# A change to a kernel

A Trainium2 kernel in raw Bass. Each change is traced through the code before it is run; then its result is given, and at the end why.

## The inputs

From the reference program:

~~~python
kernel_name = 'mk_dlrm_tower_d1_rec_r8_62ba59'
~~~

The reference program's inputs, by name, type and shape:

~~~text
dense_ctx: float32 [512, 16]
ids: int32 [512, 32]
tbl_0: float32 [1250, 16]
tbl_1: float32 [125000, 16]
tbl_2: float32 [125000, 16]
tbl_3: float32 [1000, 16]
tbl_4: float32 [1000, 16]
tbl_5: float32 [12500, 16]
tbl_6: float32 [12500, 16]
tbl_7: float32 [1250, 16]
tbl_8: float32 [12500, 16]
tbl_9: float32 [12500, 16]
tbl_10: float32 [12500, 16]
tbl_11: float32 [12500, 16]
tbl_12: float32 [12500, 16]
tbl_13: float32 [125000, 16]
tbl_14: float32 [12500, 16]
tbl_15: float32 [1250, 16]
tbl_16: float32 [125000, 16]
tbl_17: float32 [12500, 16]
tbl_18: float32 [1250, 16]
tbl_19: float32 [1250, 16]
tbl_20: float32 [1000, 16]
tbl_21: float32 [125000, 16]
tbl_22: float32 [125000, 16]
tbl_23: float32 [12500, 16]
tbl_24: float32 [1000, 16]
tbl_25: float32 [1250, 16]
tbl_26: float32 [1000, 16]
tbl_27: float32 [12500, 16]
tbl_28: float32 [1250, 16]
tbl_29: float32 [1000, 16]
tbl_30: float32 [1250, 16]
tbl_31: float32 [12500, 16]
W_top1: float32 [208, 512]
b_top1: float32 [512]
W_top2: float32 [512, 256]
b_top2: float32 [256]
W_top3: float32 [256, 1]
L0_rec_W0: float32 [32, 32, 64]
L0_rec_W1: float32 [32, 64, 64]
L0_rec_W2: float32 [32, 64, 64]
~~~

## The kernel

This version passes the check below.

~~~python
from contextlib import ExitStack
import numpy as np
import concourse.bass as bass
from concourse import mybir
F32 = mybir.dt.float32
BF16 = mybir.dt.bfloat16
I32 = mybir.dt.int32
ALU = mybir.AluOpType
ACT = mybir.ActivationFunctionType
AX_X = mybir.AxisListType.X
B, M, D, H = 512, 32, 16, 64
P = 128
CH = 512
PAIR = 2 * CH
S = PAIR // D
DC = D // 2
NP = B // S
NR = NP // 2
FH = M // 2
OUT1, OUT2, NCTX = 512, 256, 16
T1 = 5
FLAT = T1 - 1
T2 = M * H // P
PARTS = 3
DMA_TILES = (3, 4, 5, 6, 7, 8, 9, 10, 11, 12, 13, 14, 15)
KEPT_TILES = tuple(t for t in range(T2) if t not in DMA_TILES)
ORDER2 = (3, 4, 6, 0, 5, 7, 9, 1, 8, 10, 12, 2, 11, 13, 14, 15)
ORDER3 = DMA_TILES + KEPT_TILES
POOL_TILES = {("L2", 0): (5, 8, 11), ("L3", 0): (5, 8, 11, 14, 0),
              ("L2", 1): (5, 8, 11), ("L3", 1): (5, 8, 11, 14, 0)}
DVE_SLOTS = 6
POOL_SLOTS = 4
BC_SLOTS = 3
GATHERS_FIRST = 11
PAD_AT, TURN_AT, HI_AT, REST_AT, MID_AT, LO_AT, KEEP_AT = 1, 3, 4, 7, 8, 9, 9
WARM_UPS = (14, 9, 12)
WARM_FROM = 6
AHEAD = (12, 13, 14)
TOWER2_AT, TOWER3_AT = (4, 7), 11
ADD_AT = 8
SUM3_AT = 4
def fill_order():
    order = []
    for j in range(2):
        order += [("bc", j, t) for t in ORDER2 if t in KEPT_TILES]
        order += [("rep", j + 1, 0)] + [("shift", j + 1, t) for t in range(FLAT)]
    return order + [("none", 2, 0)] * (-len(order) % BC_SLOTS)
FILLS = fill_order()
REAL_FILLS = [x for x in FILLS if x[0] != "none"]
FIRST_FILLS = 1 + FLAT
COPIES = [x for x in FILLS if x[0] in ("bc", "rep")]
PRODUCTS = [(layer, j, t) for j in range(2) for layer, order in (("L2", ORDER2), ("L3", ORDER3)) for t in order]
DVE_PRODUCTS = [x for x in PRODUCTS if x[2] not in POOL_TILES[x[:2]]]
POOL_PRODUCTS = [x for x in PRODUCTS if x[2] in POOL_TILES[x[:2]]]
assert len(AHEAD) == BC_SLOTS
assert len(DVE_PRODUCTS) % DVE_SLOTS == 0 and len(POOL_PRODUCTS) % POOL_SLOTS == 0
assert all(("L2", j, ORDER2[-1]) in DVE_PRODUCTS and ("L3", j, ORDER3[-1]) in DVE_PRODUCTS for j in range(2))
assert all(x in DVE_PRODUCTS for x in PRODUCTS if x[0] == "L2" and x[2] in KEPT_TILES)
def interaction_tower(nc, ids, starts, table, sel, ident, w0a, w0b, w1, w2, ctx_t,
                      wt1, bt1, wt2, bt2, wt3, x_dram, out):
    with ExitStack() as ctx:
        def sb(name, shape, dt=F32):
            return ctx.enter_context(nc.sbuf_tensor(name, shape, dt))
        def sem(name):
            return ctx.enter_context(nc.semaphore(name))
        idx = sb("idx", [P, FH], I32)
        starts_sb = sb("starts_sb", [P, FH], I32)
        rows = sb("rows", [P, FH], I32)
        emb = sb("emb", [P, 2, FH, D])
        emb_pad = sb("emb_pad", [P, DC, 2 * M])
        sel_sb = sb("sel_sb", [PARTS * M, sel.shape[1]], BF16)
        id_sb = sb("id_sb", [P, S])
        x_hi = sb("x_hi", [2 * M, CH], BF16)
        x_mid = sb("x_mid", [2 * M, CH], BF16)
        x_lo = sb("x_lo", [2 * M, CH], BF16)
        x_rest = sb("x_rest", [2 * M, CH])
        xp = sb("xp", [PARTS * M, 2, PAIR], BF16)
        x_rep = sb("x_rep", [P, PAIR])
        first_rest = sb("first_rest", [2 * M, PAIR])
        x_all = sb("x_all", [2 * M, CH])
        x_swap = sb("x_swap", [2 * M, CH])
        x_bc = sb("x_bc", [P, T2, PAIR])
        xk1 = sb("xk1", [P, PAIR])
        xk2 = sb("xk2", [P, PAIR])
        z1 = sb("z1", [P, T1, PAIR])
        z = sb("z", [P, DVE_SLOTS, PAIR])
        zp = sb("zp", [P, POOL_SLOTS, PAIR])
        relu = sb("relu", [P, 2, CH])
        sums = sb("sums", [P, 3, B])
        w0_sb = sb("w0_sb", [P, T1, H])
        w0b_sb = sb("w0b_sb", [P, FLAT, H])
        w1_sb = sb("w1_sb", [P, T2, H])
        w2_sb = sb("w2_sb", [P, T2, H])
        wt1a_sb = sb("wt1a_sb", [P, OUT1])
        wt1b_sb = sb("wt1b_sb", [H + NCTX, OUT1])
        wt1c_sb = sb("wt1c_sb", [P, OUT1])
        wt2_sb = sb("wt2_sb", [P, OUT1 // P, OUT2])
        wt3_sb = sb("wt3_sb", [P, OUT2 // P])
        bt1_sb = sb("bt1_sb", [P, OUT1 // P])
        bt2_sb = sb("bt2_sb", [P, OUT2 // P])
        h_a = sb("h_a", [P, B])
        h_b = sb("h_b", [H + NCTX, B])
        h1 = z1[:, 0:2, :].rearrange("p a (c b) -> p (a c) b", b=B)
        h2 = z1[:, 2, :].rearrange("p (c b) -> p c b", b=B)
        upper = z1[0:H, 3:5, :].rearrange("p a (c b) -> p (a c) b", b=B)[:, 0:3, :]
        y_sb = z1[0:1, 4, B:2 * B]
        assert PARTS == 3 and PAIR == 2 * CH
        acc = ctx.enter_context(nc.psum_tensor("acc", [P, 2, CH], F32))
        bc = ctx.enter_context(nc.psum_tensor("bc", [P, BC_SLOTS, PAIR], F32))
        s_idx = sem("idx_loaded")
        s_zero = sem("padding_zeroed")
        s_rows = sem("rows_numbered")
        s_padded = sem("rows_padded")
        s_go = sem("gathers_may_start")
        s_nearly = sem("all_but_last_of_first_rows_gathered")
        s_gathered = sem("rows_gathered")
        s_const = sem("x_constants_loaded")
        s_w = sem("layer_weights_loaded")
        s_wt = sem("tower_weights_loaded")
        s_w0 = sem("w0_folded")
        s_first_turned = sem("first_pair_turned")
        s_first_hi = sem("first_pair_hi_split")
        s_first_rest = sem("first_pair_rest_left")
        s_first_mid = sem("first_pair_mid_split")
        s_first_lo = sem("first_pair_lo_split")
        s_turned = sem("rows_turned")
        s_hi = sem("hi_split")
        s_rest = sem("rest_left")
        s_mid = sem("mid_split")
        s_lo = sem("lo_split")
        s_xp = [sem(f"parts_in_place_{j}") for j in range(2)]
        s_fill = sem("psum_filled")
        s_copy = sem("replica_copied")
        s_all = sem("x_all_ready")
        s_swap = sem("x_swapped")
        s_dram = sem("x_in_dram")
        s_xd = {t: sem(f"replica_{t}_loaded") for t in DMA_TILES}
        s_z1 = sem("layer1_products")
        s_z = sem("products_by_vector")
        s_zp = sem("products_by_gpsimd")
        s_used = sem("vector_products_used")
        s_zp_used = sem("gpsimd_products_used")
        s_layer1 = sem("layer1_accumulated")
        s_xk = {n: sem(f"xk{n}_ready") for n in (1, 2)}
        s_relu = {n: sem(f"relu{n}_ready") for n in (1, 2, 3)}
        s_sum = sem("dims_summed")
        s_upper = sem("upper_moved")
        s_h = sem("tower_input_ready")
        s_m1 = sem("tower1_accumulated")
        s_h1 = sem("tower1_ready")
        s_m2 = sem("tower2_accumulated")
        s_h2 = sem("tower2_ready")
        s_m3 = sem("tower3_accumulated")
        s_y = sem("y_ready")
        s_out = sem("out_written")
        block = ctx.enter_context(nc.Block())
        def filled(r, kind, j, t=0):
            return FIRST_FILLS + r * len(REAL_FILLS) + REAL_FILLS.index((kind, j, t)) + 1
        def gathered(p):
            return 16 * (WARM_FROM + FH * p)
        def relu3_read(r, j):
            return pair(r, j) + 1
        def stored(p):
            return 16 * 2 * (p + 1)
        def swapped(p):
            return 16 * 4 * (p + 1)
        def copied(r, kind, j, t=0):
            return 1 + r * len(COPIES) + COPIES.index((kind, j, t)) + 1
        def product(r, layer, j, t):
            return r * len(DVE_PRODUCTS) + DVE_PRODUCTS.index((layer, j, t)) + 1
        def pool_product(r, layer, j, t):
            return r * len(POOL_PRODUCTS) + POOL_PRODUCTS.index((layer, j, t)) + 1
        def product1(r, j, t):
            return T1 * (2 * r + j) + t + 1
        def parts(r):
            return 16 * 2 * PARTS * (r + 1)
        def used(r, layer, j, t):
            return DVE_SLOTS + product(r, layer, j, t)
        def pair(r, j):
            return 2 * r + j + 1
        tower_parts = (slice(0, B - S), slice(B - S, B))
        first_three = bc[0:PARTS * M, FILLS.index(("shift", 2, 1)) % BC_SLOTS, :]
        def chunk(c):
            return slice(c * CH, (c + 1) * CH)
        def tower1_psum(n):
            return bc[:, n // 2, (n % 2) * B:(n % 2 + 1) * B]
        def fill_slot(kind, j, t=0):
            return FILLS.index((kind, j, t)) % BC_SLOTS
        def product_slot(layer, j, t):
            return DVE_PRODUCTS.index((layer, j, t)) % DVE_SLOTS
        def pool_slot(layer, j, t):
            return POOL_PRODUCTS.index((layer, j, t)) % POOL_SLOTS
        def wait_replica(eng, r, layer, j, t):
            if t in DMA_TILES:
                eng.wait_ge(s_xd[t], 16 * 2 * pair(r, j))
            else:
                eng.wait_ge(s_copy, copied(r, "bc", j, t))
        @block.sync
        def _(sp):
            def load_indices(p):
                for g in range(2):
                    sp.dma_start(idx[g * S:(g + 1) * S, :],
                                 ids.rearrange("(p s) (g f) -> p g s f", s=S, g=2)[p, g]).then_inc(s_idx, 16)
            def place_part(n, j):
                for c in range(2):
                    sp.dma_start(xp[n * M:(n + 1) * M, j, chunk(c)],
                                 (x_hi, x_mid, x_lo)[n][c * M:(c + 1) * M, :]).then_inc(s_xp[j], 16)
            load_indices(0)
            sp.dma_start(starts_sb[:], starts).then_inc(s_idx, 16)
            sp.dma_start(sel_sb[:], sel).then_inc(s_const, 16)
            for g in range(2):
                sp.dma_start(id_sb[g * S:(g + 1) * S, :], ident).then_inc(s_const, 16)
            sp.dma_start(w0_sb[:], w0a).then_inc(s_w, 16)
            sp.dma_start(w0b_sb[:], w0b).then_inc(s_w, 16)
            sp.dma_start(w1_sb[:], w1.rearrange("m h k -> (m h) k").rearrange("(t p) k -> p t k", p=P)
                         ).then_inc(s_w, 16)
            sp.dma_start(w2_sb[:], w2.rearrange("m h k -> (m h) k").rearrange("(t p) k -> p t k", p=P)
                         ).then_inc(s_w, 16)
            sp.dma_start(wt1a_sb[:], wt1[0:P, :]).then_inc(s_wt, 16)
            sp.dma_start(wt1b_sb[:], wt1[P:P + H + NCTX, :]).then_inc(s_wt, 16)
            for q in range(2):
                sp.dma_start(wt1c_sb[q * H:(q + 1) * H, :], wt1[P:P + H, :]).then_inc(s_wt, 16)
            sp.dma_start(wt2_sb[:], wt2.rearrange("(t p) n -> p t n", p=P)).then_inc(s_wt, 16)
            sp.dma_start(wt3_sb[:], wt3).then_inc(s_wt, 16)
            sp.dma_start(bt1_sb[:], bt1).then_inc(s_wt, 16)
            sp.dma_start(bt2_sb[:], bt2).then_inc(s_wt, 16)
            sp.dma_start(h_b[H:H + NCTX, :], ctx_t).then_inc(s_wt, 16)
            def store_x(p):
                sp.wait_ge(s_all, p + 1)
                for c in range(2):
                    sp.dma_start(x_dram[p, :, chunk(c)], x_all[c * M:(c + 1) * M, :]).then_inc(s_dram, 16)
            def swap_halves():
                for q in range(0, 2 * M, M):
                    for to, of in ((q, q + M // 2), (q + M // 2, q)):
                        sp.dma_start(x_swap[to:to + M // 2, :], x_all[of:of + M // 2, :]).then_inc(s_swap, 16)
            def load_replicas(p, t):
                for q in range(2):
                    row = x_dram[p, 2 * t + q:2 * t + q + 1, :]
                    sp.dma_start(x_bc[q * H:(q + 1) * H, t, :], row.to_broadcast([H, PAIR])
                                 ).then_inc(s_xd[t], 16)
            sp.wait_ge(s_rows, 1)
            load_indices(1)
            store_x(0)
            swap_halves()
            sp.wait_ge(s_dram, stored(0))
            for t in DMA_TILES:
                load_replicas(0, t)
            def pass_(r, j, load, more):
                p = 2 * r + j
                if load:
                    sp.wait_ge(s_rows, p + 2)
                    load_indices(p + 2)
                if not more:
                    return
                for n, s_part in enumerate((s_hi, s_mid, s_lo)):
                    sp.wait_ge(s_part, p + 1)
                    place_part(n, 1 - j)
                store_x(p + 1)
                sp.wait_ge(s_dram, stored(p + 1))
                swap_halves()
                for t in DMA_TILES:
                    if ("L3", j, t) in DVE_PRODUCTS:
                        sp.wait_ge(s_z, product(r, "L3", j, t))
                    else:
                        sp.wait_ge(s_zp, pool_product(r, "L3", j, t))
                    load_replicas(p + 1, t)
            with sp.Fori(0, NR - 1) as r:
                for j in range(2):
                    pass_(r, j, True, True)
            pass_(NR - 1, 0, False, True)
            sp.wait_ge(s_y, 2)
            sp.dma_start(out.rearrange("b n -> n b"), y_sb).then_inc(s_out, 16)
            sp.wait_ge(s_out, 16)
        @block.gpsimd
        def _(pool):
            def number_rows(p):
                pool.wait_ge(s_idx, 16 * (2 * p + 3))
                nc.gpsimd.tensor_tensor(rows[:], idx[:], starts_sb[:], ALU.add).then_inc(s_rows, 1)
            def gather(j, first, last, s_done=s_gathered):
                for f in range(first, last):
                    nc.gpsimd.indirect_dma_start(
                        emb[:, j, f, :], None, table,
                        bass.IndirectOffsetOnAxis(rows[:, f:f + 1], axis=0)).then_inc(s_done, 16)
            def multiply(r, layer, j):
                xk, s_ready = (xk1, s_xk[1]) if layer == "L2" else (xk2, s_xk[2])
                pool.wait_ge(s_ready, 4 * pair(r, j))
                for which, _, t in [x for x in POOL_PRODUCTS if x[:2] == (layer, j)]:
                    wait_replica(pool, r, layer, j, t)
                    pool.wait_ge(s_zp_used, pool_product(r, layer, j, t))
                    nc.gpsimd.tensor_tensor(zp[:, pool_slot(layer, j, t), :], x_bc[:, t, :], xk[:],
                                            ALU.mult).then_inc(s_zp, 1)
            def pass_(r, j, more):
                multiply(r, "L2", j)
                if more:
                    p = 2 * r + j + 2
                    pool.wait_ge(s_gathered, gathered(p - 1))
                    number_rows(p)
                    pool.wait_ge(s_padded, 2 * (p - 1))
                    pool.wait_ge(s_rows, p + 1)
                    nc.gpsimd.sem_inc(s_go, 1)
                    gather(j, 0, GATHERS_FIRST)
                multiply(r, "L3", j)
                if more:
                    gather(j, GATHERS_FIRST, FH)
            number_rows(0)
            pool.wait_ge(s_rows, 1)
            gather(0, 0, FH - WARM_FROM, s_nearly)
            gather(0, FH - WARM_FROM, FH)
            pool.wait_ge(s_gathered, gathered(0))
            pool.wait_ge(s_nearly, 16 * (FH - WARM_FROM))
            number_rows(1)
            pool.wait_ge(s_rows, 2)
            gather(1, 0, FH)
            with pool.Fori(0, NR - 1) as r:
                for j in range(2):
                    pass_(r, j, True)
            for j in range(2):
                pass_(NR - 1, j, False)
        @block.scalar
        def _(act):
            def copy_bc(r, j, t):
                act.wait_ge(s_z, product(r, "L2", j, t))
                nc.scalar.activation(x_bc[:, t, :], bc[:, fill_slot("bc", j, t), :], ACT.Copy).then_inc(s_copy, 1)
            def copy_rep(r, j):
                act.wait_ge(s_fill, filled(r, "rep", j))
                nc.scalar.activation(x_rep[:], bc[:, fill_slot("rep", j), :], ACT.Copy).then_inc(s_copy, 1)
            def pad(j):
                padded = emb_pad[:].rearrange("p d (c g f) -> p g d c f", c=2, g=2)
                for g in range(2):
                    nc.scalar.activation(padded[g * S:(g + 1) * S, g, :, :, :],
                                         emb[g * S:(g + 1) * S, j, :, :].rearrange("p f (c d) -> p d c f", c=2),
                                         ACT.Copy).then_inc(s_padded, 1)
            def split_hi(n, at):
                act.wait_ge(s_turned, n)
                nc.scalar.activation(x_hi[:], acc[0:2 * M, at, :], ACT.Copy).then_inc(s_hi, 1)
            def keep_x(at):
                nc.scalar.activation(x_all[:], acc[0:2 * M, at, :], ACT.Copy).then_inc(s_all, 1)
            def split_mid(n):
                act.wait_ge(s_rest, n)
                nc.scalar.activation(x_mid[:], x_rest[:], ACT.Copy).then_inc(s_mid, 1)
            def evacuate(layer, at):
                if layer < 3:
                    xk = (xk1, xk2)[layer - 1]
                    for c in range(2):
                        for half in range(2):
                            nc.scalar.activation(xk[half * H:(half + 1) * H, c * CH:(c + 1) * CH],
                                                 acc[c * H:(c + 1) * H, at, :], ACT.Relu).then_inc(s_xk[layer], 1)
                nc.scalar.activation(relu[:, at, :], acc[:, at, :], ACT.Relu).then_inc(s_relu[layer], 1)
            def move_upper(part):
                act.wait_ge(s_sum, 3 * NP - 2 + part)
                cols, layers = tower_parts[part], slice(0, 3 - part)
                nc.scalar.activation(upper[:, layers, cols], sums[H:P, layers, cols], ACT.Copy).then_inc(s_upper, 1)
            def tower1(part):
                cols = tower_parts[part]
                for n in range(OUT1 // P):
                    act.wait_ge(s_m1, (OUT1 // P) * part + n + 1)
                    nc.scalar.activation(h1[:, n, cols], tower1_psum(n)[:, cols], ACT.Relu,
                                         bias=bt1_sb[:, n:n + 1]).then_inc(s_h1, 1)
            def tower2_and_3(part):
                cols = tower_parts[part]
                for n in range(OUT2 // P):
                    act.wait_ge(s_m2, (OUT2 // P) * part + n + 1)
                    nc.scalar.activation(h2[:, n, cols], bc[:, 2, n * B:(n + 1) * B][:, cols], ACT.Relu,
                                         bias=bt2_sb[:, n:n + 1]).then_inc(s_h2, 1)
                act.wait_ge(s_m3, part + 1)
                nc.scalar.activation(y_sb[:, cols], acc[0:1, 0, cols], ACT.Copy).then_inc(s_y, 1)
            def pass_(r, j, more, last=False):
                for n, t in enumerate(ORDER2):
                    if t in KEPT_TILES:
                        copy_bc(r, j, t)
                    if last and n == 7:
                        move_upper(0)
                    if more and n == PAD_AT:
                        act.wait_ge(s_gathered, gathered(2 * r + j + 1))
                        pad(1 - j)
                    if more and n == HI_AT:
                        split_hi(pair(r, j), 1 - j)
                    if more and n == MID_AT:
                        split_mid(pair(r, j))
                    if more and n == KEEP_AT:
                        act.wait_ge(s_rest, pair(r, j))
                        act.wait_ge(s_dram, stored(2 * r + j))
                        act.wait_ge(s_swap, swapped(2 * r + j))
                        keep_x(1 - j)
                if more:
                    copy_rep(r, j + 1)
                act.wait_ge(s_used, used(r, "L2", j, ORDER2[-1]))
                evacuate(2, j)
                if more:
                    act.wait_ge(s_layer1, 2 * pair(r, j + 1))
                    evacuate(1, 1 - j)
                if last:
                    act.wait_ge(s_wt, 16 * 9)
                    tower1(0)
                    move_upper(1)
                    tower2_and_3(0)
                act.wait_ge(s_used, used(r, "L3", j, ORDER3[-1]))
                evacuate(3, j)
            nc.scalar.sem_inc(s_relu[3], 1)
            act.wait_ge(s_zero, 1)
            act.wait_ge(s_nearly, 16 * (FH - WARM_FROM))
            act.wait_ge(s_gathered, gathered(0))
            pad(0)
            for c in range(2):
                act.wait_ge(s_first_turned, c + 1)
                nc.scalar.activation(xp[0:PARTS * M, 0, chunk(c)], first_three[:, chunk(c)], ACT.Copy
                                     ).then_inc(s_first_hi, 1)
            for c in range(2):
                act.wait_ge(s_first_rest, c + 1)
                nc.scalar.activation(xp[0:2 * M, 0, chunk(c)], first_rest[:, chunk(c)], ACT.Copy
                                     ).then_inc(s_first_mid, 1)
            for c in range(2):
                kept = nc.scalar.activation(x_all[c * M:(c + 1) * M, :], first_three[0:M, chunk(c)], ACT.Copy)
            kept.then_inc(s_all, 1)
            copy_rep(-1, 2)
            act.wait_ge(s_layer1, 2)
            evacuate(1, 0)
            with act.Fori(0, NR - 1) as r:
                for j in range(2):
                    pass_(r, j, True)
            pass_(NR - 1, 0, True)
            pass_(NR - 1, 1, False, True)
            tower1(1)
            tower2_and_3(1)
        @block.vector
        def _(dve):
            def subtract_hi(n, at):
                dve.wait_ge(s_hi, n)
                nc.vector.tensor_tensor(x_rest[:], acc[0:2 * M, at, :], x_hi[:], ALU.subtract).then_inc(s_rest, 1)
            def split_lo(n):
                dve.wait_ge(s_mid, n)
                nc.vector.tensor_tensor(x_lo[:], x_rest[:], x_mid[:], ALU.subtract).then_inc(s_lo, 1)
            def sum_dims(layer, n, j, p):
                dve.wait_ge(s_relu[layer], n)
                nc.vector.tensor_reduce(sums[:, layer - 1, bass.ts(p, S)],
                                        relu[:, j, :].rearrange("p (d b) -> p b d", b=S),
                                        AX_X, ALU.add).then_inc(s_sum, 1)
            def multiply1(r, j):
                dve.wait_ge(s_copy, copied(r, "rep", j))
                for t in range(FLAT):
                    dve.wait_ge(s_fill, filled(r, "shift", j, t))
                    nc.vector.tensor_tensor(z1[:, t, :], bc[:, fill_slot("shift", j, t), :], x_rep[:],
                                            ALU.mult).then_inc(s_z1, 1)
                dve.wait_ge(s_all, 2 * r + j + 1)
                dve.wait_ge(s_swap, swapped(2 * r + j))
                nc.vector.tensor_tensor(z1[0:2 * M, FLAT, 0:CH], x_all[:], x_swap[:], ALU.mult).then_inc(s_z1, 1)
            def multiply(r, layer, j, t):
                dve.wait_ge(s_used, product(r, layer, j, t))
                out_z = z[:, product_slot(layer, j, t), :]
                if layer == "L2" and t in KEPT_TILES:
                    dve.wait_ge(s_fill, filled(r, "bc", j, t))
                    x = bc[:, fill_slot("bc", j, t), :]
                else:
                    wait_replica(dve, r, layer, j, t)
                    x = x_bc[:, t, :]
                nc.vector.tensor_tensor(out_z, x, (xk1 if layer == "L2" else xk2)[:], ALU.mult).then_inc(s_z, 1)
            def add_chunks(part):
                dve.wait_ge(s_upper, part + 1)
                dve.wait_ge(s_sum, 3 * NP - 2 + part)
                cols = tower_parts[part]
                for n, dst in list(enumerate((h_a[0:H, cols], h_a[H:P, cols], h_b[0:H, cols])))[:3 - part]:
                    nc.vector.tensor_tensor(dst, sums[0:H, n, cols], upper[:, n, cols], ALU.add).then_inc(s_h, 1)
            def layer2(r, j, steps, turn=False):
                if 0 in steps:
                    dve.wait_ge(s_xk[1], 4 * pair(r, j))
                for n in steps:
                    if ("L2", j, ORDER2[n]) in DVE_PRODUCTS:
                        multiply(r, "L2", j, ORDER2[n])
                    if turn and n == REST_AT:
                        subtract_hi(pair(r, j), 1 - j)
                    if turn and n == LO_AT:
                        split_lo(pair(r, j))
            def layers1_and_3(r, j, more):
                if more:
                    multiply1(r, j + 1)
                dve.wait_ge(s_xk[2], 4 * pair(r, j))
                for n, t in enumerate(ORDER3):
                    if ("L3", j, t) in DVE_PRODUCTS:
                        multiply(r, "L3", j, t)
                    if n == 1:
                        sum_dims(2, pair(r, j), j, 2 * r + j)
                    if more and n == 4:
                        sum_dims(1, pair(r, j + 1), 1 - j, 2 * r + j + 1)
                    if not more and n == ADD_AT:
                        add_chunks(1)
            def round_(r, more):
                layer2(r, 0, range(SUM3_AT + 1, T2), True)
                layers1_and_3(r, 0, True)
                layer2(r, 1, range(SUM3_AT + 1))
                sum_dims(3, relu3_read(r, 0), 0, 2 * r)
                layer2(r, 1, range(SUM3_AT + 1, T2), more)
                if not more:
                    add_chunks(0)
                layers1_and_3(r, 1, more)
                if more:
                    layer2(r + 1, 0, range(SUM3_AT + 1))
                sum_dims(3, relu3_read(r, 1), 1, 2 * r + 1)
            nc.vector.memset(emb_pad[:], 0.0).then_inc(s_zero, 1)
            dve.wait_ge(s_w, 16 * 4)
            for q, rows, t in ((M, M, 0), (2 * M, 2 * M, 0), (0, M, 1)):
                w, wb = w0_sb[q:q + rows, t:FLAT, :], w0b_sb[q:q + rows, t:, :]
                nc.vector.tensor_tensor(w, w, wb, ALU.add).then_inc(s_w0, 1)
            for c in range(2):
                dve.wait_ge(s_first_hi, c + 1)
                nc.vector.tensor_tensor(first_rest[:, chunk(c)], first_three[0:2 * M, chunk(c)],
                                        xp[0:2 * M, 0, chunk(c)], ALU.subtract).then_inc(s_first_rest, 1)
            for c in range(2):
                dve.wait_ge(s_first_mid, c + 1)
                nc.vector.tensor_tensor(xp[0:M, 0, chunk(c)], first_rest[0:M, chunk(c)],
                                        xp[0:M, 0, chunk(c)], ALU.subtract).then_inc(s_first_lo, 1)
            multiply1(-1, 2)
            layer2(0, 0, range(SUM3_AT + 1))
            sum_dims(1, 1, 0, 0)
            with dve.Fori(0, NR - 1) as r:
                round_(r, True)
            round_(NR - 1, False)
        @block.tensor
        def _(pe):
            def keep_warm(times, unused):
                for _ in range(times):
                    nc.tensor.matmul(unused, sel_sb[:, 0:P], sel_sb[:, 0:CH], start=True, stop=True)
            def turn_first_pair():
                pe.wait_ge(s_padded, 2)
                for c in range(2):
                    for dd, part in np.ndindex(DC, PARTS):
                        q = c * DC + dd
                        mm = nc.tensor.matmul(first_three[part * M:(part + 1) * M, q * S:(q + 1) * S],
                                              emb_pad[:, dd, c * M:(c + 1) * M], id_sb[:], start=True, stop=True)
                    mm.then_inc(s_first_turned, 1)
            def turn(p, at):
                pe.wait_ge(s_padded, 2 * (p + 1))
                for dd in range(DC):
                    mm = nc.tensor.matmul(acc[0:2 * M, at, dd * S:(dd + 1) * S], emb_pad[:, dd, :],
                                          id_sb[:], start=True, stop=True)
                mm.then_inc(s_turned, 1)
            def replicate(slot, kind, j, t):
                n = {"rep": 0, "shift": 1 + t, "bc": 1 + FLAT + t}[kind]
                for c in range(2):
                    mm = nc.tensor.matmul(bc[:, slot, c * CH:(c + 1) * CH], sel_sb[:, n * P:(n + 1) * P],
                                          xp[:, j % 2, c * CH:(c + 1) * CH], start=True, stop=True)
                mm.then_inc(s_fill, 1)
            def fill(r, n):
                if FILLS[n % len(FILLS)][0] == "none":
                    return
                before = n - BC_SLOTS
                if FILLS[before][0] == "none":
                    before -= BC_SLOTS
                kind, j, t = FILLS[before]
                if kind in ("bc", "rep"):
                    pe.wait_ge(s_copy, copied(r, kind, j, t))
                if kind == "shift":
                    pe.wait_ge(s_z1, product1(r, j, t))
                kind, j, t = FILLS[n % len(FILLS)]
                if kind == "rep":
                    pe.wait_ge(s_xp[j % 2], parts(r))
                replicate(n % BC_SLOTS, kind, j, t)
            def fill_after(r, kind, j, t, more):
                n = FILLS.index((kind, j, t)) + BC_SLOTS
                if more or n < FILLS.index(("rep", 2, 0)):
                    fill(r, n)
            def accumulate(zt, w, at, first, last):
                for c in range(2):
                    mm = nc.tensor.matmul(acc[c * H:(c + 1) * H, at, :], w, zt[:, chunk(c)],
                                          start=first, stop=last)
                return mm
            def accumulate_flat(j):
                for c in range(2):
                    rows = slice(c * M, (c + 1) * M)
                    nc.tensor.matmul(acc[c * H:(c + 1) * H, j % 2, :], w0_sb[rows, FLAT, :],
                                     z1[rows, FLAT, 0:CH], start=False, stop=True).then_inc(s_layer1, 1)
            def layer23(r, layer, j, t, n):
                w = (w1_sb if layer == "L2" else w2_sb)[:, t, :]
                if (layer, j, t) in DVE_PRODUCTS:
                    pe.wait_ge(s_z, product(r, layer, j, t))
                    zt, s_done = z[:, product_slot(layer, j, t), :], s_used
                else:
                    pe.wait_ge(s_zp, pool_product(r, layer, j, t))
                    zt, s_done = zp[:, pool_slot(layer, j, t), :], s_zp_used
                accumulate(zt, w, j, n == 0, n == T2 - 1).then_inc(s_done, 1)
            def layer1(r, j, more):
                fill_after(r, "rep", j, 0, more)
                for t in range(FLAT):
                    pe.wait_ge(s_z1, product1(r, j, t))
                    accumulate(z1[:, t, :], w0_sb[:, t, :], j % 2, t == 0, False)
                    fill_after(r, "shift", j, t, more)
                pe.wait_ge(s_z1, product1(r, j, FLAT))
                accumulate_flat(j)
                if j == 2:
                    for n, (kind, _, _) in enumerate(FILLS):
                        if kind == "none":
                            fill(r, n + BC_SLOTS)
            def tower1(part):
                cols = tower_parts[part]
                below = slice(H if part else 0, H + NCTX)
                pe.wait_ge(s_h, 3 + 2 * part)
                for n in range(OUT1 // P):
                    dst = tower1_psum(n)[:, cols]
                    nc.tensor.matmul(dst, wt1a_sb[:, n * P:(n + 1) * P], h_a[:, cols], start=True, stop=False)
                    mm = nc.tensor.matmul(dst, wt1b_sb[below, n * P:(n + 1) * P], h_b[below, cols], start=False,
                                          stop=(part == 0))
                    if part == 0:
                        mm.then_inc(s_m1, 1)
            def tower1_last_pair():
                cols = tower_parts[1]
                pe.wait_ge(s_sum, 3 * NP)
                for n in range(OUT1 // P):
                    nc.tensor.matmul(tower1_psum(n)[:, cols], wt1c_sb[:, n * P:(n + 1) * P], sums[:, 2, cols],
                                     start=False, stop=True).then_inc(s_m1, 1)
            def tower2(part, n):
                cols = tower_parts[part]
                for c in range(OUT1 // P):
                    pe.wait_ge(s_h1, (OUT1 // P) * part + c + 1)
                    mm = nc.tensor.matmul(bc[:, 2, n * B:(n + 1) * B][:, cols], wt2_sb[:, c, n * P:(n + 1) * P],
                                          h1[:, c, cols], start=(c == 0), stop=(c == OUT1 // P - 1))
                mm.then_inc(s_m2, 1)
            def tower3(part):
                cols = tower_parts[part]
                for c in range(OUT2 // P):
                    pe.wait_ge(s_h2, (OUT2 // P) * part + c + 1)
                    mm = nc.tensor.matmul(acc[0:1, 0, cols], wt3_sb[:, c:c + 1], h2[:, c, cols],
                                          start=(c == 0), stop=(c == OUT2 // P - 1))
                mm.then_inc(s_m3, 1)
            def pass_(r, j, more, last=False):
                pe.wait_ge(s_relu[1], pair(r, j))
                for n, t in enumerate(ORDER2):
                    layer23(r, "L2", j, t, n)
                    if t in KEPT_TILES and FILLS[FILLS.index(("bc", j, t)) + BC_SLOTS][0] == "bc":
                        fill_after(r, "bc", j, t, more)
                    if n in AHEAD and (more or j == 0):
                        fill(r, FILLS.index(("rep", j + 1, 0)) + AHEAD.index(n))
                    if not last and n == TURN_AT:
                        pe.wait_ge(s_relu[3], relu3_read(r, j - 1))
                        turn(2 * r + j + 1, 1 - j)
                if not last:
                    pe.wait_ge(s_all, 2 * r + j + 2)
                    layer1(r, j + 1, more)
                if last:
                    pe.wait_ge(s_wt, 16 * 9)
                    pe.wait_ge(s_copy, copied(r, "bc", j, KEPT_TILES[-1]))
                    tower1(0)
                pe.wait_ge(s_relu[2], pair(r, j))
                for n, t in enumerate(ORDER3):
                    layer23(r, "L3", j, t, n)
                    if last and n in TOWER2_AT:
                        tower2(0, TOWER2_AT.index(n))
                    if last and n == TOWER3_AT:
                        tower3(0)
            pe.wait_ge(s_const, 16 * 3)
            pe.wait_ge(s_nearly, 16 * (FH - WARM_FROM))
            keep_warm(WARM_UPS[0], bc[:, 0, 0:CH])
            turn_first_pair()
            keep_warm(WARM_UPS[1], bc[:, 0, 0:CH])
            pe.wait_ge(s_first_lo, 2)
            for n, (kind, j, t) in enumerate(FILLS):
                if (kind, j) == ("rep", 2) or (kind, j) == ("shift", 2) and t < BC_SLOTS - 1:
                    if (kind, t) == ("shift", 1):
                        pe.wait_ge(s_all, 1)
                    mm = replicate(n % BC_SLOTS, kind, j, t)
            pe.wait_ge(s_w, 16 * 4)
            pe.wait_ge(s_w0, 3)
            nc.tensor.sem_inc(s_used, DVE_SLOTS)
            nc.tensor.sem_inc(s_zp_used, POOL_SLOTS)
            layer1(-1, 2, True)
            keep_warm(WARM_UPS[2], acc[:, 1, :])
            with pe.Fori(0, NR - 1) as r:
                for j in range(2):
                    pass_(r, j, True)
            pass_(NR - 1, 0, False)
            pass_(NR - 1, 1, False, True)
            tower1(1)
            tower1_last_pair()
            for n in range(OUT2 // P):
                tower2(1, n)
            tower3(1)
def selections():
    q = np.arange(P)
    rows = [q % M]
    rows += [(q % M + 4 * t + q // M) % M for t in range(FLAT)]
    rows += [2 * t + q // H for t in range(T2)]
    return np.concatenate([(np.arange(PARTS * M)[:, None] % M == r[None, :]) for r in rows], axis=1)
def kernel(**inputs):
    import ml_dtypes
    import concourse.bacc as bacc
    from concourse.bass_utils import run_bass_kernel_spmd
    nc = bacc.Bacc("TRN2", target_bir_lowering=False, num_devices=1)
    arrays = {}
    def give(name, a):
        a = np.ascontiguousarray(a)
        arrays[name] = a
        return nc.dram_tensor(name, a.shape, mybir.dt.from_np(a.dtype), kind="ExternalInput").ap()
    w0 = np.asarray(inputs["L0_rec_W0"])
    m = np.arange(M)
    shift = np.arange(M // 2 + 1)[:, None]
    direct = w0[m[None, :], (m[None, :] + shift) % M]
    mirror = w0[(m[None, :] + shift) % M, m[None, :]]
    tiled = [a[:16].reshape(4, P, H).transpose(1, 0, 2) for a in (direct, mirror)]
    last = direct[M // 2, np.arange(P) % M][:, None, :]
    starts = np.cumsum([0] + [inputs[f"tbl_{f}"].shape[0] for f in range(M - 1)]).astype(np.int32)
    args = [
        give("ids_dram", inputs["ids"]),
        give("starts_dram", np.repeat(starts.reshape(2, FH), S, axis=0)),
        give("table_dram", np.concatenate([inputs[f"tbl_{f}"] for f in range(M)], axis=0)),
        give("sel_dram", selections().astype(ml_dtypes.bfloat16)),
        give("ident_dram", np.eye(S, dtype=np.float32)),
        give("w0a_dram", np.concatenate([tiled[0], last], axis=1)),
        give("w0b_dram", tiled[1]),
        give("w1_dram", inputs["L0_rec_W1"]),
        give("w2_dram", inputs["L0_rec_W2"]),
        give("ctx_dram", np.asarray(inputs["dense_ctx"]).T),
        give("wt1_dram", inputs["W_top1"]),
        give("bt1_dram", np.asarray(inputs["b_top1"]).reshape(OUT1 // P, P).T),
        give("wt2_dram", inputs["W_top2"]),
        give("bt2_dram", np.asarray(inputs["b_top2"]).reshape(OUT2 // P, P).T),
        give("wt3_dram", np.asarray(inputs["W_top3"]).reshape(OUT2 // P, P).T),
    ]
    out = nc.dram_tensor("out_dram", (B, 1), F32, kind="ExternalOutput").ap()
    x_dram = nc.dram_tensor("x_dram", (NP, M, PAIR), F32).ap()
    interaction_tower(nc, *args, x_dram, out)
    return run_bass_kernel_spmd(nc, [arrays], core_ids=[0]).results[0]["out_dram"]
~~~

## The check

Each version is built for the chip and then run in the instruction-level simulator with its race detector on. The run must end, and the outputs must be finite and agree with the reference within bounds. A version can fail by a data race, a semaphore race, a deadlock, NaN or inf, wrong values, a read of memory that it has not written, or a refusal by the build. The simulator fills memory that was never written with NaN and refuses most reads of bytes that still belong to an earlier tile.

## Change 1, to the kernel above

~~~diff
--- before.py
+++ after.py
@@ -33,8 +33,8 @@
 BC_SLOTS = 3
 GATHERS_FIRST = 11
 PAD_AT, TURN_AT, HI_AT, REST_AT, MID_AT, LO_AT, KEEP_AT = 1, 3, 4, 7, 8, 9, 9
-WARM_UPS = (14, 9, 12)
-WARM_FROM = 6
+WARM_UPS = (19, 9, 12)
+WARM_FROM = 8
 AHEAD = (12, 13, 14)
 TOWER2_AT, TOWER3_AT = (4, 7), 11
 ADD_AT = 8
@@ -68,6 +68,7 @@
         rows = sb("rows", [P, FH], I32)
         emb = sb("emb", [P, 2, FH, D])
         emb_pad = sb("emb_pad", [P, DC, 2 * M])
+        unread = sb("unread", [P, 2])
         sel_sb = sb("sel_sb", [PARTS * M, sel.shape[1]], BF16)
         id_sb = sb("id_sb", [P, S])
         x_hi = sb("x_hi", [2 * M, CH], BF16)
@@ -398,6 +399,7 @@
                 evacuate(3, j)
             nc.scalar.sem_inc(s_relu[3], 1)
             act.wait_ge(s_zero, 1)
+            nc.scalar.activation(unread[:, 1:2], unread[:, 0:1], ACT.Copy)
             act.wait_ge(s_nearly, 16 * (FH - WARM_FROM))
             act.wait_ge(s_gathered, gathered(0))
             pad(0)
@@ -495,6 +497,7 @@
                 if more:
                     layer2(r + 1, 0, range(SUM3_AT + 1))
                 sum_dims(3, relu3_read(r, 1), 1, 2 * r + 1)
+            nc.vector.memset(unread[:], 0.0)
             nc.vector.memset(emb_pad[:], 0.0).then_inc(s_zero, 1)
             dve.wait_ge(s_w, 16 * 4)
             for q, rows, t in ((M, M, 0), (2 * M, 2 * M, 0), (0, M, 1)):
~~~

### Trace

1. The hunks, in order.
 - `WARM_UPS` goes from (14, 9, 12) to (19, 9, 12): five more matmuls in the first `keep_warm`, into `bc[:, 0, 0:CH]`.
 - `WARM_FROM` goes from 6 to 8: it moves `gathered(p)`, the `s_nearly` thresholds and the split of the first gather.
 - New SBUF buffer `unread`, [P, 2] fp32.
 - New ScalarE Copy from `unread[:, 0:1]` to `unread[:, 1:2]`, after the `s_zero` wait.
 - New VectorE memset of `unread`, ahead of the memset of `emb_pad`.

2. Gather counts before the loop. FH = 16. `gather(0, 0, FH - WARM_FROM, s_nearly)` issues columns 0..7, so `s_nearly` ends at 128. `gather(0, FH - WARM_FROM, FH)` issues columns 8..15, adding 128 to `s_gathered`. `gathered(0)` = 16 * 8 = 128. The three waiters on `s_nearly` (Pool, ScalarE, TensorE) all ask for 16 * (16 - 8) = 128. Every wait asks for the full total of the DMAs issued so far, which is what the Trainium skill's DMA page requires, since an intermediate value names no particular bytes.

3. Could gathers of the second group help to meet the wait for `gathered(0)`? Pool runs `pool.wait_ge(s_gathered, gathered(0))` and the `s_nearly` wait before `number_rows(1)` and `gather(1, 0, FH)`. No increment of the second group can come before 128 is reached. Closed by that wait.

4. Counts in the loop. `gather(1, 0, 16)` brings `s_gathered` to 128 + 256 = 384, and `gathered(1)` = 16 * 24 = 384. At r = 0, j = 0, p = 2: Pool waits for 384, then issues 11 + 5 gathers, reaching 640 = `gathered(2)`. At a middle trip, r = 1, j = 1, p = 5: it waits for `gathered(4)` = 16 * 72 = 1152, and the group ends at 1408 = `gathered(5)`. NP = 8, so the last group is p = 7: 16 * 120 = 1920, which ScalarE asks for at r = 3, j = 0 through `gathered(2 * r + j + 1)`. All agree.

5. Does reuse of `rows` or `idx` depend on the old split? `number_rows(1)` overwrites `rows` only after both semaphores have covered all 16 first gathers. Columns 0..7 are covered by `s_nearly`, 8..15 by `s_gathered`. ScalarE also waits for both before `pad(0)`. No column is lost.

6. Do the extra warm-ups touch live PSUM? FILLS has 3 + 5 entries for j = 0, 3 + 5 for j = 1, then two "none". `("shift", 2, 1)` is index 13, so `first_three` is slot 1. The warm-ups write slot 0, first chunk, a separate 2 KiB bank from slot 1. Nobody reads slot 0 before `replicate` refills it with `start=True`; `("shift", 2, 0)`, index 12, is the one placed there, later on the same TensorE queue. The operands `sel_sb[:, 0:P]` and `sel_sb[:, 0:CH]` are loaded under `s_const` >= 48. Five more independent groups of one matmul each change neither data nor semaphore.

7. Who writes `unread` before the Copy? `nc.vector.memset(unread[:], 0.0)` has no increment; the next memset carries `s_zero`. Can `s_zero` reach 1 while the first memset is unfinished? The Trainium skill states that VectorE's queue is strict FIFO, and its Vector page says the next op does not start until the pipe has emptied, though an op that is not held may start earlier. That page also warns that this drain does not make a same-engine read-after-write safe. Here the reader is on another engine, behind the completion of a later and much longer instruction: 512 elements against 2 per partition. The increment belongs to an engine instruction, not to a trailing nop. The first memset's writes precede it in the stream.

8. The Copy itself: input column 0, output column 1, both [128, 1] fp32 in SBUF, with disjoint bytes. Its output overwrites a column the memset wrote, ordered by the same wait. Nothing reads column 1 later, and nothing rewrites column 0. Its next ScalarE neighbours are waits and then `pad(0)`, on other buffers. The value is 0.0, so no NaN arises. A Copy is an ordinary ScalarE function.

9. Does the moved `emb_pad` memset matter? It still raises `s_zero` once, to 1, and `pad(0)` still follows that wait. `s_zero` has no other writer.

10. Space. `unread` adds 8 bytes per partition, a small growth. The start stays a multiple of 4 for fp32 and of 2 for the bf16 buffers after it. No shape elsewhere changes.

11. Weighing: the gather totals match on the first, middle and last groups, and the warm-ups write an unread bank. The riskiest new access is the ScalarE read of `unread`; it is closed by `act.wait_ge(s_zero, 1)` behind the later memset in VectorE's in-order queue. What doubt remains is whether the race detector credits that order. The forecast is that the version passes.

Verdict before the run: it passes the check (chance of passing: 93 in 100).

### Result

The version passed the check.

## Why change 1 passed

A near version failed with a data race:

~~~text
RaceCondition: Single-core race (core 0)
WRITE(emb_pad) without proper synchronization with prior op READ(emb_pad) which is Activation instruction #1, but this WRITE is only synchronized with Activation instructions through #0.
Prior Instruction I-1013 : ACT Activation wait:S[padding_zeroed]>=1 out=[dt.float32@x_rep_set:[[1024, 128], [1, 64]]] in=[dt.float32@emb_pad_set:[[512, 128], [1, 64]], 0, 1, 0] func=ActivationFunctionType.Copy 
Current Instruction I-1016 : ACT Activation wait:S[rows_gathered]>=128 out=[dt.float32@emb_pad_set:[[512, 64], [32, 16], [1, 16]]] in=[dt.float32@emb_set:[[512, 64], [1, 8], [8, 2], [16, 16]], 0, 1, 0] func=ActivationFunctionType.Copy  update:S[rows_padded]++1
~~~

From that version to this one:

~~~diff
--- before.py
+++ after.py
@@ -34,5 +34,5 @@
 GATHERS_FIRST = 11
 PAD_AT, TURN_AT, HI_AT, REST_AT, MID_AT, LO_AT, KEEP_AT = 1, 3, 4, 7, 8, 9, 9
-WARM_UPS = (16, 5, 12)
+WARM_UPS = (19, 9, 12)
 WARM_FROM = 8
 AHEAD = (12, 13, 14)
@@ -69,4 +69,5 @@
         emb = sb("emb", [P, 2, FH, D])
         emb_pad = sb("emb_pad", [P, DC, 2 * M])
+        unread = sb("unread", [P, 2])
         sel_sb = sb("sel_sb", [PARTS * M, sel.shape[1]], BF16)
         id_sb = sb("id_sb", [P, S])
@@ -399,5 +400,5 @@
             nc.scalar.sem_inc(s_relu[3], 1)
             act.wait_ge(s_zero, 1)
-            nc.scalar.activation(x_rep[:, 0:2 * M], emb_pad[:, 0, :], ACT.Copy)
+            nc.scalar.activation(unread[:, 1:2], unread[:, 0:1], ACT.Copy)
             act.wait_ge(s_nearly, 16 * (FH - WARM_FROM))
             act.wait_ge(s_gathered, gathered(0))
@@ -497,4 +498,5 @@
                     layer2(r + 1, 0, range(SUM3_AT + 1))
                 sum_dims(3, relu3_read(r, 1), 1, 2 * r + 1)
+            nc.vector.memset(unread[:], 0.0)
             nc.vector.memset(emb_pad[:], 0.0).then_inc(s_zero, 1)
             dve.wait_ge(s_w, 16 * 4)
~~~

The easiest place to break is the added, uncounted ScalarE Copy in front of `pad(0)`. It has no `then_inc`, and no wait between it and `pad(0)` is on a ScalarE increment, so nothing there covers its completion. It is safe only because its operands are private: `nc.scalar.activation(unread[:, 1:2], unread[:, 0:1], ACT.Copy)` reads and writes bytes that no later instruction touches.

The near version put `nc.scalar.activation(x_rep[:, 0:2 * M], emb_pad[:, 0, :], ACT.Copy)` there. I-1013 is that Copy, reading `emb_pad`. I-1016 is an activation of `pad(0)`, writing `emb_pad` under `wait:S[rows_gathered]>=128`. The waits between them are on `s_nearly` and `s_gathered`, which only gathers raise, so the write is synchronized "only ... through #0" and not with #1. The rule comes from the message: on ScalarE a write after a read still needs a wait or an explicit drain that covers the read.

The input of `unread` is supplied by `nc.vector.memset(unread[:], 0.0)`, queued before the memset that raises `s_zero`. The Copy follows `act.wait_ge(s_zero, 1)`. The checker accepted that order.

The gather split also holds: 8 columns give 128 on `s_nearly`, and `gathered(0)` is 16 * 8 = 128.

The trace in hindsight. The forecast was right. Step 8 decided it: the ScalarE neighbours work "on other buffers" and nothing touches `unread` later, which is the property that the near version lacks. Step 7 covers the other side, the uncounted memset behind `s_zero`. The recount gives 384, 640, 1152, 1408 and 1920 for the gathers, FILLS indices 12 and 13 in slots 0 and 1, and 512 elements in `emb_pad`. Step 11 ranks the read of `unread` as riskiest, while the near run shows the danger in the reuse of the Copy's operands by later ScalarE work. Its open doubt, whether the detector credits the in-order memsets, is settled for the checker by the pass; for a chip it was not run.

To carry over. When a warm-up instruction without an increment is added to the queue of an engine other than TensorE, check that no later instruction, even on the same engine, writes what it reads or touches what it writes without a wait or an explicit drain that covers it, and that its own input is written before a wait it follows.
